# A change to a kernel

A Trainium2 kernel in raw Bass. Each change is traced through the code before it is run; then its result is given, and at the end why.

## The inputs

The reference program's inputs, by name, type and shape:

~~~text
L0_attn_a_x: float32 [8, 512, 256]
L0_attn_a_Wq: float32 [256, 1024]
L0_attn_a_Wk: float32 [256, 2048]
L0_attn_a_Wv: float32 [256, 2048]
L0_attn_a_Wb: float32 [256, 16]
L0_attn_a_Wa: float32 [256, 8]
L0_attn_a_A_log: float32 [8]
L0_attn_a_dt_bias: float32 [8]
L0_attn_a_conv_q_w: float32 [1024, 1, 4]
L0_attn_a_conv_k_w: float32 [2048, 1, 4]
L0_attn_a_conv_v_w: float32 [2048, 1, 4]
L0_attn_a_Wg: float32 [256, 1024]
L0_attn_a_norm_w: float32 [128]
L0_attn_a_Wo: float32 [1024, 256]
L0_attn_b_Wq: float32 [256, 2048]
L0_attn_b_Wk: float32 [256, 512]
L0_attn_b_Wv: float32 [256, 512]
L0_attn_b_Wg: float32 [2048, 4]
L0_attn_b_Wd: float32 [512, 4]
L0_attn_b_Wo: float32 [2048, 256]
L0_ffn_W1: float32 [512, 256]
L0_ffn_b1: float32 [512]
L0_ffn_W2: float32 [512, 512]
L0_ffn_b2: float32 [512]
L0_ffn_W3: float32 [256, 512]
L0_ffn_b3: float32 [256]
~~~

## The kernel

This version passes the check below. Parts that the changes do not touch are left out, as marked.

~~~python
from contextlib import ExitStack
import numpy as np
import concourse.bass as bass
from concourse import mybir
ACT = mybir.ActivationFunctionType
ALU = mybir.AluOpType
F32 = mybir.dt.float32
F32R = mybir.dt.float32r
AX_X = mybir.AxisListType.X
P = 128
B, L, D = 8, 512, 256
KD = D // P
TT = L // P
H = 8
NJ = 2
C = 64
# ... lines 17 to 23 left out
HKV, G = 4, 4
UNREACHED = 1.0e28
NLEV = 7
# ... lines 27 to 66 left out
        self.eng, self.sem, self.n, self.base = eng, sem, 0, 0
# ... lines 68 to 77 left out
def build_tables(nc, io, sems):
    BH = B * H
    with ExitStack() as ctx:
        def sb(name, shape, dtype=F32):
            return ctx.enter_context(nc.sbuf_tensor(name, shape, dtype))
# ... lines 83 to 87 left out
        heads = sb("t_heads", [C, 2 * H])
        x = sb("t_x", [P, TT, D])
        xn = sb("t_xn", [P, TT, D])
# ... lines 91 to 260 left out
NB = 6
def delta_rule(nc, io, sems):
    with ExitStack() as ctx:
        def sb(name, shape, dtype=F32):
            return ctx.enter_context(nc.sbuf_tensor(name, shape, dtype))
# ... lines 266 to 275 left out
        x_hi, x_lo = (sb(f"g_x_{i}", [P, KD, L], F32R) for i in ("hi", "lo"))
        w_hi, w_lo = (two(f"g_w_{i}", [P, KD, NB, P], F32R) for i in ("hi", "lo"))
# ... lines 278 to 296 left out
        U = two("g_U", [P, NC, P])
# ... lines 298 to 306 left out
        at = two("g_at", [P, NC, C])
# ... lines 308 to 317 left out
        on = sb("g_on", [P, TT, P])
        oT = sb("g_oT", [P, L])
# ... lines 320 to 345 left out
        def _(sp):
            sp.dma_start(const[:], io["consts"]).then_inc(s["d_const"], 16)
            sp.dma_start(norm_w[:], io["norm_w"]).then_inc(s["d_const"], 16)
            def store(u):
                sp.wait_ge(s["d_oT"], u + 1)
                sp.dma_start(io["oT_d"][bass.ds(u, 1)].rearrange("a p l -> p (a l)"), oT[:]).then_inc(s["d_store"], 16)
            def weights(h, par):
                for i, piece in enumerate((w_hi, w_lo)):
                    sp.dma_start(piece[par][:].rearrange("p k n c -> p (k n) c").bitcast(F32),
                                 io["ws_d"][bass.ds(h, 1), i:i + 1].rearrange("a i p n c -> p (a i n) c")).then_inc(s[f"d_w{par}"], 16)
                sp.dma_start(taps[par][:], io["taps"][bass.ds(h, 1)].rearrange("a p n t -> p (a n) t")).then_inc(s[f"d_w{par}"], 16)
# ... lines 357 to 368 left out
            with sp.Fori(0, B) as b:
                sp.wait_ge(s["d_xsplit"], 2 * b + 1)
                sp.dma_start(xT[:], io["xT_d"][bass.ds(b, 1)].rearrange("a p k l -> p (a k) l")).then_inc(s["d_xT"], 16)
# ... lines 372 to 379 left out
        def _(pe):
            M = nc.tensor
# ... lines 382 to 390 left out
            def transposes(bank, src, n, sem):
                dst = by_chunk(bank)
                for c in range(n):
                    mm = M.transpose(dst[:, c, :], src(c), ident)
                mm.then_inc(sem, 1)
# ... lines 396 to 415 left out
            def lev_un(u, l, hf):
                pe.wait_ge(s["d_nus"], NL2 * u + 2 * l + hf + 1)
                for c in range(HC):
                    rows = C if l == NLEV - 1 and c else P
                    mm = M.matmul(lev[hf][0:rows, c, 0:C], T[0:rows, hf * HC + c, 0:rows], nu[0:rows, hf * HC + c, :], start=True, stop=True)
                mm.then_inc(s["d_un"], 1)
            def lev_T(u, o, l, hf):
                pe.wait_ge(s["d_U"], NL2 * u + 1 + 2 * l + hf + 1)
                for c in range(HC):
                    rows = C if l == NLEV - 2 and c else P
                    mm = M.transpose(lev[hf][0:rows, c, 0:rows], U[o][0:rows, hf * HC + c, 0:rows], ident[0:rows, 0:rows])
                mm.then_inc(s["d_T"], 1)
            def chain_ks(u, par, c):
                pe.wait_ge(s["d_S"], (NC - 1) * u + c)
                M.matmul(chn[:, 0, :], knT[par][:, c, :], S[c % 2][:], start=True, stop=True).then_inc(s["d_ks"], 1)
            def chain_u(u, par, c):
# ... lines 432 to 436 left out
                M.matmul(chn[:, 1, :], U[par][:, c, :], bv[par][:, 0, :] if c == 0 else R[:], start=True, stop=True).then_inc(s["d_u"], 1)
            def chain_s(u, par, c, made):
# ... lines 439 to 444 left out
                if c < NC - 1:
                    M.matmul(chn[:, 2, :], kend[par][:, c, :], us[:], start=True, stop=True).then_inc(s["d_ds"], 1)
                dst = ob[(c % 2) * C:(c % 2 + 1) * C, c // 2, :]
# ... lines 448 to 457 left out
            def turn(u, par, pair, b, own=True, inverse=True):
                o = 1 - par
                made = u + 1 if inverse else u
                rows = lambda x: x[:].rearrange("p (c t) j -> p c (t j)", c=NC)
# ... lines 462 to 475 left out
                if own:
                    pe.wait_ge(s["d_gm"], u + 1)
                    pe.wait_ge(s["d_L"], 2 * u + 2)
                    M.matmul(dm_b[:], rep[:, 1, :], gsum[:, 1], start=True, stop=True).then_inc(s["d_dm"], 1)
# ... lines 480 to 482 left out
                if own:
                    M.matmul(dmt_b[:], rep[:, 2, :], gsum[:, 0], start=True, stop=True).then_inc(s["d_dm"], 1)
                for l in range(1, 5):
# ... lines 486 to 497 left out
                    if own and l == 1:
                        pe.wait_ge(s["d_exp"], 3 * u + 1)
                        M.matmul(gam_b[:], rep[:, 0, :], gsum[:, 0], start=True, stop=True).then_inc(s["d_dm"], 1)
# ... lines 501 to 552 left out
                if own:
                    pe.wait_ge(s["d_qsq"], u + 1)
                    pe.wait_ge(s["d_knT"], 2 * u + 2)
                    dst = by_chunk(kq_b, C)
# ... lines 557 to 559 left out
                    for hf in (0, 1):
                        dst = by_chunk(gram_b[hf])
# ... lines 562 to 575 left out
        def _(act):
            A = nc.scalar.activation
            def silu(u, n):
                act.wait_ge(s["d_conv"], 5 * u + 1 + n + 1)
                dst = {K0: kT[:, :, 0], K1: kT[:, :, 1], V0: vT[:, :, 0], V1: vT[:, :, 1], QB: qT[:]}[n]
                if n == QB:
                    act.wait_ge(s["d_qg"], u + 1)
                A(dst, conv[n % 2][:], ACT.Silu).then_inc(s["d_silu"], 1)
            def first_tap(u, par, n):
                act.wait_ge(s["d_silu"], 5 * u + max(n, 1))
                act.wait_ge(s["d_proj"], NB * u + 1 + n + 1)
                A(conv[n % 2][:], BANK[n][:], ACT.Copy, scale=taps[par][:, n, CONV - 1:CONV]).then_inc(s["d_tap"], 1)
            def copy_u(u, c):
                act.wait_ge(s["d_u"], NC * u + c + 1)
                A(us[:], chn[:, 1, :], ACT.Copy).then_inc(s["d_us"], 1)
            def copy_T(u, l, hf):
                act.wait_ge(s["d_T"], NT2 * u + 2 * l + hf + 1)
                if l == 0:
                    A(half(T, hf), lev[hf][:], ACT.Copy).then_inc(s["d_Tc"], 1)
                elif l == NLEV - 2:
                    A(half(T, hf)[0:C, :, 0:C], lev[hf][0:C, :, 0:C], ACT.Copy).then_inc(s["d_Tc"], 1)
                else:
                    A(blk(half(T, hf), l, 0), blk(lev[hf][:], l, 0), ACT.Copy).then_inc(s["d_Tc"], 1)
            def turn(u, par, pair=None, own=True, inverse=True):
# ... lines 600 to 605 left out
                if own:
                    act.wait_ge(s["d_dm"], 3 * u + 1)
                    A(dm[:].rearrange("p c n -> p (c n)"), dm_b[:], ACT.Exp).then_inc(s["d_exp"], 1)
                if inverse:
                    copy_T(u, 0, 1)
                if own:
                    act.wait_ge(s["d_dm"], 3 * u + 2)
                    A(dmt[:].rearrange("p c n -> p (c n)"), dmt_b[:], ACT.Exp).then_inc(s["d_exp"], 1)
                    first_tap(u, par, K1)
                for l in range(1, 5):
# ... lines 616 to 619 left out
                    if own and l == 1:
                        act.wait_ge(s["d_dm"], 3 * u + 3)
                        act.wait_ge(s["d_qg"], u + 1)
                        A(gam[:], gam_b[:], ACT.Exp).then_inc(s["d_exp"], 1)
# ... lines 624 to 643 left out
                A(osq[:], ob[:], ACT.Square).then_inc(s["d_osq"], 1)
                if own:
                    silu(u, QB)
                    act.wait_ge(s["d_kss"], u + 1)
                    A(ssd[:], ss[:], ACT.Sqrt).then_inc(s["d_ksd"], 1)
                    act.wait_ge(s["d_qtr"], u + 1)
                    A(sqq[:].rearrange("p m n -> p (m n)"), qtr_b[:], ACT.Square).then_inc(s["d_qsq"], 1)
                for hf in (0, 1):
                    if inverse:
                        copy_T(u, 5, hf)
                    if own:
                        act.wait_ge(s["d_kntr"], 2 * u + 1 + hf)
                        A(half(knT[par], hf), by_chunk(kntr_b[hf]), ACT.Copy).then_inc(s["d_knT"], 1)
                act.wait_ge(s["d_oden"], u + 1)
                A(osd[:], oden[:], ACT.Sqrt).then_inc(s["d_osd"], 1)
                if own:
                    act.wait_ge(s["d_proj"], NB * u + 1 + NB)
                    act.wait_ge(s["d_oT"], u + 2)
                    A(gate[par][:], BANK[GB][:], ACT.Silu).then_inc(s["d_gate"], 1)
# ... lines 663 to 670 left out
        def _(dve):
# ... lines 672 to 675 left out
            def convolve(u, par, n, first, last):
                y, x = conv[n % 2], BANK[n]
                for k in range(first, last):
# ... lines 679 to 681 left out
                    else:
                        dve.wait_ge(ch.sem, ch.base + conv_link[0])
# ... lines 684 to 695 left out
            def lev_add(u, o, l, hf):
                dst = blk(half(U[o], hf), l, 1)
                if l == 0:
# ... lines 699 to 701 left out
                    V.tensor_tensor(dst, dst, packed(half(nu, hf), l), ALU.add).then_inc(s["d_U"], 1)
                else:
                    dve.wait_ge(s["d_un"], NT2 * u + 2 * (l - 1) + hf + 1)
                    rows = C if l == NLEV - 1 else P
                    V.tensor_tensor(dst[0:rows], dst[0:rows], packed(lev[hf][:, :, 0:C], l)[0:rows], ALU.add).then_inc(s["d_U"], 1)
            def chain_R(u, par, c):
                dve.wait_ge(s["d_ks"], (NC - 1) * u + c)
                V.scalar_tensor_tensor(out=R[:], in0=chn[:, 0, :], scalar=ctab[par][:, 0, c:c + 1], in1=bv[par][:, c, :],
                                       op0=ALU.mult, op1=ALU.add).then_inc(s["d_R"], 1)
            def chain_S(u, par, c):
# ... lines 712 to 714 left out
                else:
                    ins = V.scalar_tensor_tensor(out=S[(c + 1) % 2][:], in0=S[c % 2][:], scalar=ctab[par][:, 1, c:c + 1], in1=chn[:, 2, :],
                                                 op0=ALU.mult, op1=ALU.add)
                ins.then_inc(s["d_S"], 1)
            def finish_a(u, par):
                dve.wait_ge(s["d_osq"], u + 1)
                ch.link(V.tensor_reduce(oss[:], osq[:], AX_X, ALU.add))
                V.scalar_tensor_tensor(out=oden[:], in0=oss[:], scalar=1.0 / P, in1=qden[par][:], op0=ALU.mult, op1=ALU.add).then_inc(s["d_oden"], 1)
# ... lines 723 to 726 left out
            def finish_c(u, par):
                dve.wait_ge(s["d_ot"], u + 1)
                dve.wait_ge(s["d_store"], 16 * u + 17)
                V.scalar_tensor_tensor(out=oT[:], in0=chn[:].rearrange("p m n -> p (m n)"), scalar=norm_w[:], in1=gate[par][:],
                                       op0=ALU.mult, op1=ALU.mult).then_inc(s["d_oT"], 1)
            def turn(u, par, pair=None, own=True, inverse=True, base=None):
                ch.turn(u * PER if base is None else base)
                o = 1 - par
                if own:
# ... lines 736 to 738 left out
                    ch.link(V.tensor_tensor(g_parts[C:P, :], g_low[par][C:P, :], g_parts[C:P, :], ALU.subtract))
# ... lines 740 to 801 left out
                if own:
                    dve.wait_ge(s["d_qsq"], u + 1)
                    ch.link(V.tensor_reduce(ssq[:], sqq[:], AX_X, ALU.add))
# ... lines 805 to 809 left out
                if own:
                    dve.wait_ge(s["d_kq"], u + 1)
                    dve.wait_ge(s["d_dp"], 2 * u + 2)
                    V.tensor_tensor(at[par][:], by_chunk(kq_b, C), dmt[:], ALU.mult).then_inc(s["d_at"], 1)
# ... lines 814 to 819 left out
            for t in (oT, knT[0], kend[0], bv[0], U[0], knT[1], kend[1], bv[1]):
# ... lines 821 to 825 left out
            with dve.Fori(0, B) as b:
# ... lines 827 to 832 left out
        def _(pool):
            G = nc.gpsimd
            def split_x(b):
# ... lines 836 to 839 left out
                G.tensor_tensor(flat(x_hi), flat(xT), one, ALU.mult).then_inc(s["d_xsplit"], 1)
                pool.wait_ge(s["d_xsplit"], 2 * b + 2)
                G.tensor_tensor(flat(x_lo), flat(xT), flat(x_hi), ALU.subtract).then_inc(s["d_xsplit"], 1)
# ... lines 843 to 862 left out
            for t in (U[1], Lm, T, at[0], at[1], qg[0], qg[1], gate[0], gate[1], ctab[0], ctab[1]):
# ... lines 864 to 874 left out
            with pool.Fori(0, B) as b:
# ... lines 876 to 880 left out
          "d_proj", "d_tap", "d_rep", "d_xsplit", "d_gm0", "d_gm", "d_dm", "d_exp", "d_conv", "d_silu", "d_gate", "d_ktr", "d_ksq", "d_kss", "d_ksd",
          "d_kn", "d_kntr", "d_knT", "d_qtr", "d_qsq", "d_vtr", "d_bv", "d_kq", "d_at", "d_gram", "d_L", "d_init", "d_dp",
          "d_kend", "d_qg", "d_nu", "d_nus", "d_un", "d_U", "d_T", "d_Tc",
          "d_ks", "d_R", "d_u", "d_us", "d_ds", "d_S", "d_o", "d_osq", "d_oden", "d_osd", "d_on", "d_ot", "d_oT", "d_dve"]
def feed_forward(nc, io, sems, p, src, dst, delta_out):
    with ExitStack() as ctx:
        def sb(name, shape, dtype=F32):
            return ctx.enter_context(nc.sbuf_tensor(f"{p}_{name}", shape, dtype))
        def ps(name, shape):
            return ctx.enter_context(nc.psum_tensor(f"{p}_{name}", shape, F32))
        def parts(name, shape):
            return tuple(sb(f"{name}_{i}", shape, F32R) for i in ("hi", "lo"))
        s = {n: sems[f"{p}_{n}"] for n in FFN_SEMS}
# ... lines 894 to 906 stand in the diff
        stats, mv, rstd, eps = sb("stats", [P, TT, 6]), sb("mv", [P, TT, 2]), sb("rstd", [P, TT]), sb("eps", [P, 1])
        mark, start = sb("mark", [P, 1]), sb("start", [P, 1])
# ... lines 909 to 922 stand in the diff
            with eng.Fori(0, (B - 4) // 2) as bp:
                for par in (1, 0):
                    body(bp * 2 + 2 - par, par, False, 2)
            body(B - 3, 1, False, 2)
            body(B - 2, 0, False, 1)
            body(B - 1, 1, False, 0)
        block = ctx.enter_context(nc.Block())
        @block.sync
# ... lines 931 to 973 stand in the diff
            def product(out, terms):
                n = 0
                for hi, lo, moving_hi, moving_lo in terms:
                    for a, c in ((hi, moving_hi), (lo, moving_hi), (hi, moving_lo)):
# ... lines 978 to 990 stand in the diff
                pe.wait_ge(s["xn"], b + 1)
                for k in range(KD):
                    for m in range(TT):
                        mm = M.transpose(xps[k][:, m * P:(m + 1) * P], xn[:, m, k * P:(k + 1) * P], ident[:])
                    mm.then_inc(s["tr"], 1)
            def layer_one(b, first):
                pe.wait_ge(s["x_hi"], KD * b + KD)
                pe.wait_ge(s["x_lo"], KD * b + KD)
                for n in range(N1):
                    if not first:
                        pe.wait_ge(s["h2v" if n % 2 else "h2a"], 2 * b - 2 + n // 2 + 1)
                    at = slice(n * P, (n + 1) * P)
                    product(hid[n][:], [(w1[0][:, k, at], w1[1][:, k, at], x_hi[:, k, :], x_lo[:, k, :]) for k in range(KD)]).then_inc(s["l1"], 1)
            def layer_two(n):
# ... lines 1005 to 1016 stand in the diff
                if first:
# ... lines 1018 to 1036 stand in the diff
            layer_three(B - 1)
        @block.scalar
        def _(act):
            A = nc.scalar.activation
            def norm(b):
                act.wait_ge(s["mv"], b + 1)
                A(rstd[:], mv[:, :, 1], ACT.Sqrt, bias=eps[:]).then_inc(s["std"], 1)
            def columns(b):
# ... lines 1045 to 1104 stand in the diff
            V = nc.vector
            ch = Chain(dve, s["dve"])
            ADD = 2 if delta_out else 0
            PER = TT + 1 + TT + ADD
            def norm(b, par):
                ch.turn(b * PER)
                dve.wait_ge(s[f"x{par}"], 8 * b - 8 * par + 16)
                for i in range(ADD):
                    dve.wait_ge(s["wo"], 2 * b + 1 + i)
                    t = x[par][:, 2 * i:2 * i + 2, :]
                    ch.link(V.tensor_tensor(t, t, wide[i][:], ALU.add))
                V.memset(mark[:], 0.0).then_inc(s["xin"], 1)
                for m in range(TT):
# ... lines 1118 to 1120 left out
                    ins = V.bn_aggr(mv[:, m, :], stats[:, m, :])
                ins.then_inc(s["mv"], 1)
                dve.wait_ge(s["std"], b + 1)
                ch.link(V.reciprocal(rstd[:], rstd[:]))
                for m in range(TT):
                    ch.link(V.tensor_scalar(xn[:, m, :], x[par][:, m, :], mv[:, m, 0:1], rstd[:, m:m + 1], ALU.subtract, ALU.mult))
                V.memset(mark[:], 0.0).then_inc(s["xn"], 1)
                assert ch.n == PER
            def columns(b):
                for k in range(KD):
                    dve.wait_ge(s["x_hi"], KD * b + k + 1)
                    V.tensor_tensor(x_lo[:, k, :], xps[k][:], x_hi[:, k, :], ALU.subtract).then_inc(s["x_lo"], 1)
            def relu(b, n, bias, done, free, first, sem):
# ... lines 1134 to 1140 stand in the diff
            def result(b, par):
                dve.wait_ge(s["xb"], b + 1)
                for i in (0, 1):
                    dve.wait_ge(s["l3"], 2 * b + 1 + i)
                    t = xb[par][:, 2 * i:2 * i + 2, :]
                    V.tensor_tensor(t, t, wide[i][:], ALU.add).then_inc(s["y"], 1)
# ... lines 1147 to 1175 stand in the diff
        @block.gpsimd
        def _(pool):
# ... lines 1178 to 1221 stand in the diff
        def sb(name, shape):
            return ctx.enter_context(nc.sbuf_tensor(f"a_{name}", shape, F32))
        def ps(name, shape):
            return ctx.enter_context(nc.psum_tensor(f"a_{name}", shape, F32))
        s = {n: sems[f"a_{n}"] for n in ATTN_SEMS}
        const = sb("const", [P, NCONST])
        cc = {k: const[:, lo:hi] for k, (lo, hi) in CONSTS.items()}
        ident = cc["ident"]
        NQ, NK = HKV * G, HKV
        GW = G * P + 2 * P
        SCALE = float(P) ** -0.5
        TAIL = TT - 1
        wqT, wvT = sb("wqT", [P, NQ, D]), sb("wvT", [P, NK, D])
# ... lines 1235 to 1237 left out
        wo = sb("wo", [P, G, D])
        xin, x, xn = sb("xin", [P, TT, D]), sb("x", [P, TT, D]), sb("xn", [P, TT, D])
# ... lines 1240 to 1244 left out
        bias = sb("bias", [P, TT, L])
# ... lines 1246 to 1248 left out
        low = [sb(f"low{i}", [P, TT]) for i in (0, 1)]
# ... lines 1250 to 1253 left out
        oT = sb("oT", [P, G, L])
# ... lines 1255 to 1261 left out
        first = [0, L, 2 * L - P, 3 * L - 3 * P]
        block = ctx.enter_context(nc.Block())
        def loop(eng, turn, before=None, after=None):
# ... lines 1265 to 1272 left out
            with eng.Fori(0, B - 1) as b:
                batch(b, False)
            batch(B - 1, True)
        @block.sync
        def _(sp):
            rows = lambda ap: ap.rearrange("a (m p) d -> p (a m) d", p=P)
            def load_x(b):
                sp.dma_start(xin[:], rows(io[src][bass.ds(b, 1)])).then_inc(s["xin"], 16)
            def load_w(n):
                sp.dma_start(w[:], io["w_groups"][bass.ds(n, 1)].rearrange("a p k n -> p (a k) n")).then_inc(s["w"], 16)
            def load_wo(n):
                sp.dma_start(wo[:], io["wo_b"][bass.ds(n * G * P, G * P)].rearrange("(g p) d -> p g d", p=P)).then_inc(s["wo"], 16)
# ... lines 1285 to 1291 left out
            def before(b, last):
                if not last:
                    sp.wait_ge(s["xn"], b + 1)
# ... lines 1295 to 1302 left out
            def after(b, last):
                sp.wait_ge(s["xadd"], 2 * HKV * b + 2 * HKV + 1)
                sp.dma_start(rows(io[dst][bass.ds(b, 1)]), x[:]).then_inc(s["out"], 16)
            loop(sp, turn, before, after)
            sp.wait_ge(s["out"], 16 * B + 1)
            sp.wait_ge(s["w"], 16 * B * HKV + 16)
            sp.wait_ge(s["wo"], 16 * B * HKV + 16)
        @block.tensor
        def _(pe):
            M = nc.tensor
            def pro_transposes(b):
                pe.wait_ge(s["xn"], b + 1)
                for k, bank in ((0, pa), (1, pb)):
                    for m in range(TT):
                        mm = M.transpose(bank[:, m * P:(m + 1) * P], xn[:, m, k * P:(k + 1) * P], ident)
                    mm.then_inc(s["tr"], 1)
            def pro_rows(b):
                pe.wait_ge(s["xTa"], b + 1)
                pe.wait_ge(s["xTv"], b + 1)
                for bank, wt in ((pa, wqg), (pb, wvd)):
                    for k in range(KD):
                        mm = M.matmul(bank[0:HKV, :], wt[:, k, :], xT[:, k, :], start=(k == 0), stop=(k == KD - 1))
                mm.then_inc(s["rows"], 1)
            def pro_spread(b, half):
# ... lines 1327 to 1331 left out
                for bank, n in ((pa, 2 * half), (pb, 2 * half + 1)):
                    M.matmul(bank[:], cc["pick_group"][0:HKV, n * P:(n + 1) * P], krow[:], start=True, stop=True).then_inc(s["spread"], 1)
            def query(t, g):
# ... lines 1335 to 1338 left out
                for k in range(KD):
                    mm = M.matmul(qbank(g)[:], w[:, k, g * P:(g + 1) * P], xT[:, k, :], start=(k == 0), stop=(k == KD - 1))
                mm.then_inc(s["q"], 1)
            def scores(t, g):
                pe.wait_ge(s["qT"], G * t + g + 1)
                for i in range(TT):
                    j = g * TT + i
                    pe.wait_ge(s["lg"], G * TT * t + max(j, 1))
                    M.matmul(sc[i % 2][:, 0:width(i)], qT[g % 2][:, i * P:(i + 1) * P], kT[:, 0:width(i)], start=True, stop=True).then_inc(s["sc"], 1)
            def flag_rows(t):
                pe.wait_ge(s["fl"], t + 1)
                pe.wait_ge(s["vt"], t + 1)
                for i in range(TAIL):
                    mm = M.transpose(pb[0:TAIL, i * P:(i + 1) * P], fl[:, i, :], ident)
                mm.then_inc(s["ftr"], 1)
            def turn_probs(t, g):
                pe.wait_ge(s["nrm"], G * t + g + 1)
                for k in range(TT):
                    bank, at = place[k]
                    for i in range(k, TT):
                        mm = M.transpose(tp[bank][:, at + (i - k) * P:at + (i - k + 1) * P], pr[g % 2][:, i, k * P:(k + 1) * P], ident)
                    if k != 2:
                        mm.then_inc(s["ptr"], 1)
            def values(t, g):
                pe.wait_ge(s["pta"], 2 * G * t + 2 * g + 2)
                pe.wait_ge(s["ptv"], G * t + g + 1)
                pe.wait_ge(s["oT"], G * t + g + 1)
                for k in range(TT):
                    M.matmul(out[:, k * P:L], v[:, k, :], pt[:, first[k]:first[k] + L - k * P], start=(k == 0), stop=False)
                if g == 0:
                    pe.wait_ge(s["frow"], t + 1)
                M.matmul(out[:, 0:TAIL * P], vtail[:], frow[:], start=False, stop=True).then_inc(s["pv"], 1)
            def turn(b, n, t, nxt):
                pe.wait_ge(s["w"], 16 * t + 16)
                pe.wait_ge(s["xadd"], 2 * t + 1)
                for k in range(KD):
                    mm = M.matmul(pa[:], w[:, k, G * P:(G + 1) * P], xT[:, k, :], start=(k == 0), stop=(k == KD - 1))
# ... lines 1376 to 1381 left out
                for m in range(TT):
                    for k in range(KD):
                        mm = M.matmul(pb[:, m * P:(m + 1) * P], xT[:, k, m * P:(m + 1) * P], w[:, k, (G + 1) * P:GW], start=(k == 0), stop=(k == KD - 1))
# ... lines 1385 to 1387 left out
                for m in range(1, TT):
                    mm = M.matmul(pb[0:TAIL, 0:P], cc["tails"][:, m * TAIL:(m + 1) * TAIL], v[:, m, :], start=(m == 1), stop=(m == TT - 1))
# ... lines 1390 to 1411 left out
                pe.wait_ge(s["wo"], 16 * t + 16)
                pe.wait_ge(s["oT"], G * t + G + 1)
                for bank, ms in ((pa, (0, 1)), (pb, (2, 3))):
                    for j, m in enumerate(ms):
                        for g in range(G):
                            mm = M.matmul(bank[:, j * D:(j + 1) * D], oT[:, g, m * P:(m + 1) * P], wo[:, g, :], start=(g == 0), stop=(g == G - 1))
# ... lines 1418 to 1433 left out
        def _(act):
            A = nc.scalar.activation
            def pro_std(b):
                act.wait_ge(s["mv"], b + 1)
                A(rstd[:], mv[:, :, 1], ACT.Sqrt, bias=eps[:]).then_inc(s["std"], 1)
            def pro_columns(b):
                act.wait_ge(s["tr"], 2 * b + 1)
                A(xT[:, 0, :], pa[:], ACT.Copy).then_inc(s["xTa"], 1)
            def pro_gate(b):
                act.wait_ge(s["gc"], b + 1)
                A(sig[:], sig[:], ACT.Exp, scale=-1.0).then_inc(s["sig"], 1)
            def pro_keep(b):
                for half in (0, 1):
                    act.wait_ge(s["spread"], 4 * b + 2 * half + 1)
                    A(kb[:, 2 * half, :], pa[:], ACT.Copy).then_inc(s["kba"], 1)
# ... lines 1449 to 1453 left out
            def evac(t, g):
                act.wait_ge(s["ptr"], 3 * G * t + 3 * g + 2)
                A(pt[:, first[1]:first[2]], tp[1][:, 0:L - P], ACT.Copy).then_inc(s["pta"], 1)
                act.wait_ge(s["ptr"], 3 * G * t + 3 * g + 3)
                A(pt[:, first[2]:first[2] + 3 * P], tp[2][:, 0:3 * P], ACT.Copy).then_inc(s["pta"], 1)
            def head_out(t, g):
                act.wait_ge(s["pv"], G * t + g + 1)
                A(oT[:, g, :], out[:], ACT.Copy).then_inc(s["oT"], 1)
            def turn(b, n, t, nxt):
# ... lines 1463 to 1465 left out
                A(v[:], pb[:].rearrange("p (m d) -> p m d", m=TT), ACT.Copy).then_inc(s["v"], 1)
                evac(t, 0)
                act.wait_ge(s["vtp"], t + 1)
                A(vtail[:], pb[0:TAIL, 0:P], ACT.Copy).then_inc(s["vt"], 1)
# ... lines 1470 to 1495 left out
        def _(dve):
# ... lines 1497 to 1500 left out
            def pro_norm(b):
# ... lines 1502 to 1513 left out
                V.memset(mark[:, G * TT + 1:G * TT + 2], 0.0).then_inc(s["xn"], 1)
            def pro_columns(b):
                dve.wait_ge(s["tr"], 2 * b + 2)
                V.tensor_copy(xT[:, 1, :], pb[:]).then_inc(s["xTv"], 1)
            def pro_bias(b):
                pch.turn(b * PRO, 2 * TT + 1)
                dve.wait_ge(s["rows"], b + 1)
# ... lines 1521 to 1527 left out
                V.scalar_tensor_tensor(out=krow[:], in0=brow[:], scalar=1.0 / SCALE, in1=pen[:], op0=ALU.mult, op1=ALU.add).then_inc(s["krow"], 1)
# ... lines 1529 to 1535 left out
            def logits(t, g):
                for i in range(TT):
                    dve.wait_ge(s["sc"], G * TT * t + g * TT + i + 1)
                    V.memset(mark[:, g * TT + i:g * TT + i + 1], 0.0)
                    V.tensor_tensor_reduce(pr[g % 2][:, i, 0:width(i)], sc[i % 2][:, 0:width(i)], bias[:, i, 0:width(i)],
                                           -SCALE, 3.0e38, ALU.add, ALU.min, low[g % 2][:, i:i + 1]).then_inc(s["lg"], 1)
# ... lines 1542 to 1553 left out
            def turn(b, n, t, nxt):
# ... lines 1555 to 1591 left out
                for i, bank in enumerate((pa, pb)):
                    dve.wait_ge(s["y"], 2 * t + 1 + i)
                    xi = x[:, 2 * i:2 * i + 2, :]
                    V.tensor_tensor(xi, xi, bank[:].rearrange("p (m d) -> p m d", m=2), ALU.add).then_inc(s["xadd"], 1)
# ... lines 1596 to 1609 left out
        def _(pool):
# ... lines 1611 to 1617 left out
            def before(b, last):
                pool.wait_ge(s["xin"], 16 * b + 16)
                pool.wait_ge(s["out"], 16 * b + 1)
                Gp.tensor_tensor(x[:], xin[:], start[:, 0:1].unsqueeze(2).to_broadcast([P, TT, D]), ALU.add).then_inc(s["xc"], 1)
# ... lines 1622 to 1633 left out
STAGES = [
    (T_SEMS, build_tables),
    (D_SEMS, delta_rule),
    ([f"f_{n}" for n in FFN_SEMS], lambda nc, io, sems: feed_forward(nc, io, sems, "f", "x", "x1_d", True)),
    ([f"a_{n}" for n in ATTN_SEMS], lambda nc, io, sems: attention(nc, io, sems, "x1_d", "x2_d")),
    ([f"h_{n}" for n in FFN_SEMS], lambda nc, io, sems: feed_forward(nc, io, sems, "h", "x2_d", "out", False)),
]
def build(nc, io):
    for names, stage in STAGES:
        with ExitStack() as ctx:
            sems = {n: ctx.enter_context(nc.semaphore(n)) for n in names}
            stage(nc, io, sems)
            if stage is not STAGES[-1][1]:
                with nc.Block() as block:
                    @block.sync
                    def _(sp):
                        for sem in sems.values():
                            sp.sem_clear(sem)
def kernel(**inputs):
# ... lines 1653 to 1658 left out
    def heads(w):
        n = w.shape[1] // (H * P)
        return w.reshape(KD, P, n, H, P).transpose(3, 1, 0, 2, 4)
# ... lines 1662 to 1684 left out
    io = {k: nc.dram_tensor(k, v.shape, mybir.dt.from_np(v.dtype), kind="ExternalInput").ap() for k, v in arrays.items()}
    io["xT_d"] = nc.dram_tensor("xT_d", (B, P, KD, L), F32).ap()
    io["ws_d"] = nc.dram_tensor("ws_d", (H + 1, 2, P, KD * NB, P), F32).ap()
    io["tab_d"] = nc.dram_tensor("tab_d", (B, H, P, 5 * NC), F32).ap()
    io["oT_d"] = nc.dram_tensor("oT_d", (B * H + 3, P, L), F32).ap()
    io["x1_d"] = nc.dram_tensor("x1_d", (B, L, D), F32).ap()
    io["x2_d"] = nc.dram_tensor("x2_d", (B, L, D), F32).ap()
    io["out"] = nc.dram_tensor("out", (B, L, D), F32, kind="ExternalOutput").ap()
# ... lines 1693 to 1695 left out
~~~

## The check

Each version is built for the chip and then run in the instruction-level simulator with its race detector on. The run must end, and the outputs must be finite and agree with the reference within bounds. A version can fail by a data race, a semaphore race, a deadlock, NaN or inf, wrong values, a read of memory that it has not written, or a refusal by the build. The simulator fills memory that was never written with NaN and refuses most reads of bytes that still belong to an earlier tile.

## Change 1, to the kernel above

~~~diff
--- before.py
+++ after.py
@@ -894,13 +894,11 @@
         ident = sb("ident", [P, P])
         F1, F2 = io["w1T"].shape[1], io["w2T"].shape[1]
         N1, N2 = F1 // P, F2 // P
-        raw_a = sb("raw_a", [P, max(N1 * F2, H * D)])
-        raw_1, raw_3 = sb("raw_1", [P, KD * F1]), sb("raw_3", [P, N2 * D])
-        w1, w2, w3 = parts("w1", [P, KD, F1]), parts("w2", [P, N1, F2]), parts("w3", [P, N2, D])
+        raw_1, raw_2 = sb("raw_1", [P, KD * F1]), sb("raw_2", [P, N1 * F2])
+        w1, w2, w3 = parts("w1", [P, KD, F1]), parts("w2", [P, N1, F2]), sb("w3", [P, N2, D])
         b1, b2, b3 = sb("b1", [P, N1]), sb("b2", [P, N2]), sb("b3", [P, D])
-        wo = parts("wo", [P, H, D]) if delta_out else None
-        oT = sb("oT", [P, H, L]) if delta_out else None
-        o_hi, o_lo = parts("o", [P, H, L]) if delta_out else (None, None)
+        wo = sb("wo", [P, H, D]) if delta_out else None
+        oT = [sb(f"oT{i}", [P, H, L]) for i in (0, 1)] if delta_out else None
         x = [sb(f"x{i}", [P, TT, D]) for i in (0, 1)]
         xb = [sb(f"xb{i}", [P, TT, D]) for i in (0, 1)]
         xn = sb("xn", [P, TT, D])
@@ -909,14 +907,14 @@
         x_hi, x_lo = parts("xT", [P, KD, L])
         hs = sb("hs", [P, N1, L])
         h1_hi, h1_lo = parts("h1", [P, N1, L])
-        h2_hi, h2_lo = parts("h2", [P, N2, L])
+        h2 = sb("h2", [P, N2, L])
         wide = [ps(f"wide{i}", [P, 2, D]) for i in (0, 1)]
         xps = [ps(f"xps{i}", [P, L]) for i in (0, 1)]
         hid = [ps(f"hid{i}", [P, L]) for i in range(4)]
         rows = lambda ap: ap.rearrange("a (m p) d -> p (a m) d", p=P)
         flat = lambda t: t[:].rearrange("p k n -> p (k n)")
         assert N1 == N2 == 4
-        weights = ([(wo, raw_a, "wo_in")] if delta_out else []) + [(w1, raw_1, "w1_in"), (w2, raw_a, "w2_in"), (w3, raw_3, "w3_in")]
+        weights = [(w1, raw_1, "w1_in"), (w2, raw_2, "w2_in")]
         READY = {name: i + 1 for i, (_, _, name) in enumerate(weights)}
         def turns(eng, body):
             body(0, 0, True, 2)
@@ -931,43 +929,41 @@
         def _(sp):
             def load(b, par):
                 sp.dma_start(x[par][:], rows(io[src][bass.ds(b, 1)])).then_inc(s[f"x{par}"], 16)
-            def load_heads(b):
-                sp.dma_start(oT[:], io["oT_d"][bass.ds(b * H + 3, H)].rearrange("h p l -> p h l")).then_inc(s["oT"], 16)
+            def load_heads(b, par):
+                sp.dma_start(oT[par][:], io["oT_d"][bass.ds(b * H + 3, H)].rearrange("h p l -> p h l")).then_inc(s[f"oT{par}"], 16)
             def store(b, par):
                 sp.wait_ge(s["y"], 2 * b + 3)
-                sp.dma_start(rows(io[dst][bass.ds(b, 1)]), xb[par][:]).then_inc(s["out"], 16)
+                sp.dma_start(rows(io[dst][bass.ds(b, 1)]), xb[par][:]).then_inc(s[f"out{par}"], 16)
             def rows_of(name):
                 return io[name].rearrange("(k p) n -> p k n", p=P)
             load(0, 0)
             if delta_out:
-                sp.dma_start(raw_a[:, 0:H * D].rearrange("p (h d) -> p h d", h=H), rows_of("wo_a")).then_inc(s["wo_in"], 16)
-                load_heads(0)
+                sp.dma_start(wo[:], rows_of("wo_a")).then_inc(s["wo_in"], 16)
+                load_heads(0, 0)
             sp.dma_start(ident[:], io["consts"][:, CONSTS["ident"][0]:CONSTS["ident"][1]]).then_inc(s["id"], 16)
             sp.dma_start(raw_1[:].rearrange("p (k n) -> p k n", k=KD), rows_of("w1T")).then_inc(s["w1_in"], 16)
             sp.dma_start(b1[:], io["b1"]).then_inc(s["bias"], 16)
             sp.dma_start(b2[:], io["b2"]).then_inc(s["bias"], 16)
             sp.dma_start(b3[:], io["b3"].partition_broadcast(P)).then_inc(s["bias"], 16)
             load(1, 1)
-            sp.dma_start(raw_3[:].rearrange("p (k n) -> p k n", k=N2), rows_of("w3T")).then_inc(s["w3_in"], 16)
+            sp.dma_start(raw_2[:].rearrange("p (k n) -> p k n", k=N1), rows_of("w2T")).then_inc(s["w2_in"], 16)
+            sp.dma_start(w3[:], rows_of("w3T")).then_inc(s["w3_in"], 16)
             if delta_out:
-                sp.wait_ge(s["w_lo"], READY["wo_in"])
-            sp.dma_start(raw_a[:, 0:N1 * F2].rearrange("p (k n) -> p k n", k=N1), rows_of("w2T")).then_inc(s["w2_in"], 16)
-            if delta_out:
-                sp.wait_ge(s["o_lo"], H)
-                load_heads(1)
+                load_heads(1, 1)
             def turn(b, par, first, more):
                 if more == 2:
                     sp.wait_ge(s["xb"], b + 1)
                     sp.wait_ge(s["xn"], b + 1)
                     load(b + 2, par)
                     if delta_out:
-                        sp.wait_ge(s["o_lo"], H * b + 2 * H)
-                        load_heads(b + 2)
+                        sp.wait_ge(s["wo"], 2 * b + 2)
+                        load_heads(b + 2, par)
                 if not first:
                     store(b - 1, 1 - par)
             turns(sp, turn)
             store(B - 1, 1)
-            sp.wait_ge(s["out"], 16 * B)
+            sp.wait_ge(s["out0"], 8 * B)
+            sp.wait_ge(s["out1"], 8 * B)
         @block.tensor
         def _(pe):
             M = nc.tensor
@@ -978,13 +974,17 @@
                         mm = M.matmul(out, a, c, start=(n == 0), stop=(n == 3 * len(terms) - 1))
                         n += 1
                 return mm
-            def project_out(b, first):
-                pe.wait_ge(s["o_lo"], H * b + H)
+            def single(out, terms):
+                for i, (a, c) in enumerate(terms):
+                    mm = M.matmul(out, a, c, start=(i == 0), stop=(i == len(terms) - 1))
+                return mm
+            def project_out(b, par, first):
+                pe.wait_ge(s[f"oT{par}"], 8 * b - 8 * par + 16)
                 for m in range(TT):
                     if not first and m % 2 == 0:
                         pe.wait_ge(s["y"], 2 * b - 2 + m // 2)
                     at = slice(m * P, (m + 1) * P)
-                    mm = product(wide[m // 2][:, m % 2, :], [(o_hi[:, h, at], o_lo[:, h, at], wo[0][:, h, :], wo[1][:, h, :]) for h in range(H)])
+                    mm = single(wide[m // 2][:, m % 2, :], [(oT[par][:, h, at], wo[:, h, :]) for h in range(H)])
                     if m % 2:
                         mm.then_inc(s["wo"], 1)
             def turn_rows(b):
@@ -1005,12 +1005,13 @@
                 at = slice(n * P, (n + 1) * P)
                 product(hid[n][:], [(w2[0][:, k, at], w2[1][:, k, at], h1_hi[:, k, :], h1_lo[:, k, :]) for k in range(N1)]).then_inc(s["l2"], 1)
             def layer_three(b):
-                pe.wait_ge(s["h2_lo"], N2 * b + N2)
+                pe.wait_ge(s["h2a"], 2 * b + 2)
+                pe.wait_ge(s["h2v"], 2 * b + 2)
                 if not delta_out:
                     pe.wait_ge(s["y"], 2 * b + 1)
                 for m in range(TT):
                     at = slice(m * P, (m + 1) * P)
-                    mm = product(wide[m // 2][:, m % 2, :], [(h2_hi[:, k, at], h2_lo[:, k, at], w3[0][:, k, :], w3[1][:, k, :]) for k in range(N2)])
+                    mm = single(wide[m // 2][:, m % 2, :], [(h2[:, k, at], w3[:, k, :]) for k in range(N2)])
                     if m % 2:
                         mm.then_inc(s["l3"], 1)
             def turn(b, par, first, more):
@@ -1018,19 +1019,20 @@
                     pe.wait_ge(s["w_lo"], READY["w1_in"])
                 layer_one(b, first)
                 if first:
-                    pe.wait_ge(s["w_lo"], READY["w3_in"])
+                    pe.wait_ge(s["w_lo"], READY["w2_in"])
+                    pe.wait_ge(s["w3_in"], 16)
                 else:
                     layer_three(b - 1)
                 if more and delta_out:
-                    project_out(b + 1, first)
+                    project_out(b + 1, 1 - par, first)
                 pe.wait_ge(s["h1_lo"], N1 * b + N1)
                 for n in range(N2):
                     if more and n == N2 - 1:
                         turn_rows(b + 1)
                     layer_two(n)
             if delta_out:
-                pe.wait_ge(s["w_lo"], READY["wo_in"])
-                project_out(0, True)
+                pe.wait_ge(s["wo_in"], 16)
+                project_out(0, 0, True)
             pe.wait_ge(s["id"], 16)
             turn_rows(0)
             turns(pe, turn)
@@ -1045,60 +1047,34 @@
                 for k in range(KD):
                     act.wait_ge(s["tr"], KD * b + k + 1)
                     A(x_hi[:, k, :], xps[k][:], ACT.Copy).then_inc(s["x_hi"], 1)
-            def heads(b, hs_):
-                for h in hs_:
-                    A(o_hi[:, h, :], oT[:, h, :], ACT.Copy).then_inc(s["o_hi"], 1)
             def relu(b, n, bias, done, free, first, sem):
                 act.wait_ge(s[done], 4 * b + n + 1)
                 if not first:
                     act.wait_ge(s[free[0]], 4 * b + free[1] + n + 1)
-                A(hs[:, n, :], hid[n][:], ACT.Relu, bias=bias[:, n:n + 1]).then_inc(s[sem], 1)
+                A((h2 if done == "l2" else hs)[:, n, :], hid[n][:], ACT.Relu, bias=bias[:, n:n + 1]).then_inc(s[sem], 1)
             def high(b, n, hi, have, sem):
                 act.wait_ge(s[have], 2 * b + n // 2 + 1)
                 A(hi[:, n, :], hs[:, n, :], ACT.Copy).then_inc(s[sem], 1)
             def turn(b, par, first, more):
                 for n in (0, 2):
-                    relu(b, n, b1, "l1", ("h2_lo", -4), first, "h1a")
+                    relu(b, n, b1, "l1", ("h1_lo", -4), first, "h1a")
                     high(b, n + 1, h1_hi, "h1v", "h1ah")
-                split = delta_out and more == 2
-                if split:
-                    act.wait_ge(s["oT"], 16 * b + 48)
-                    act.wait_ge(s["wo"], 2 * b + 4)
-                    heads(b + 2, (0, 1))
                 if more:
                     norm(b + 1)
-                relu(b, 0, b2, "l2", ("h1_lo", 0), False, "h2a")
-                if split:
-                    heads(b + 2, (2, 3))
-                high(b, 1, h2_hi, "h2v", "h2ah")
-                if split:
-                    heads(b + 2, (4, 5))
-                relu(b, 2, b2, "l2", ("h1_lo", 0), False, "h2a")
-                if split:
-                    heads(b + 2, (6, 7))
+                relu(b, 0, b2, "l2", None, True, "h2a")
+                relu(b, 2, b2, "l2", None, True, "h2a")
                 if more:
                     columns(b + 1)
-                high(b, 3, h2_hi, "h2v", "h2ah")
             act.wait_ge(s["eps"], 1)
             def split(i):
                 pair, raw, name = weights[i]
                 act.wait_ge(s[name], 16)
                 A(flat(pair[0]), raw[:, 0:pair[0].shape[1] * pair[0].shape[2]], ACT.Copy).then_inc(s["w_hi"], 1)
             split(0)
-            if delta_out:
-                act.wait_ge(s["oT"], 16)
-                heads(0, range(H))
-                split(1)
             norm(0)
             columns(0)
-            for i in range(2 if delta_out else 1, len(weights)):
-                split(i)
+            split(1)
             act.wait_ge(s["bias"], 48)
-            if delta_out:
-                act.wait_ge(s["oT"], 32)
-                act.wait_ge(s["wo"], 2)
-                act.wait_ge(s["o_lo"], H)
-                heads(1, range(H))
             turns(act, turn)
         @block.vector
         def _(dve):
@@ -1134,7 +1110,7 @@
                 dve.wait_ge(s[done], 4 * b + n + 1)
                 if not first:
                     dve.wait_ge(s[free[0]], 4 * b + free[1] + n + 1)
-                V.tensor_scalar(hs[:, n, :], hid[n][:], bias[:, n:n + 1], 0.0, ALU.add, ALU.max).then_inc(s[sem], 1)
+                V.tensor_scalar((h2 if done == "l2" else hs)[:, n, :], hid[n][:], bias[:, n:n + 1], 0.0, ALU.add, ALU.max).then_inc(s[sem], 1)
             def high(b, n, hi, have, sem):
                 dve.wait_ge(s[have], 2 * b + n // 2 + 1)
                 V.tensor_copy(hi[:, n, :], hs[:, n, :]).then_inc(s[sem], 1)
@@ -1147,29 +1123,24 @@
             def turn(b, par, first, more):
                 for n in (0, 2):
                     high(b, n, h1_hi, "h1a", "h1vh")
-                    relu(b, n + 1, b1, "l1", ("h2_lo", -4), first, "h1v")
+                    relu(b, n + 1, b1, "l1", ("h1_lo", -4), first, "h1v")
                 if not first:
                     result(b - 1, 1 - par)
                 if more:
                     norm(b + 1, 1 - par)
-                high(b, 0, h2_hi, "h2a", "h2vh")
-                relu(b, 1, b2, "l2", ("h1_lo", 0), False, "h2v")
-                high(b, 2, h2_hi, "h2a", "h2vh")
+                relu(b, 1, b2, "l2", None, True, "h2v")
                 if more:
                     columns(b + 1)
-                relu(b, 3, b2, "l2", ("h1_lo", 0), False, "h2v")
+                relu(b, 3, b2, "l2", None, True, "h2v")
             def split(i):
                 pair, raw, _ = weights[i]
                 dve.wait_ge(s["w_hi"], i + 1)
                 V.tensor_tensor(flat(pair[1]), raw[:, 0:pair[0].shape[1] * pair[0].shape[2]], flat(pair[0]), ALU.subtract).then_inc(s["w_lo"], 1)
             dve.wait_ge(s["eps"], 1)
             split(0)
-            if delta_out:
-                split(1)
             norm(0, 0)
             columns(0)
-            for i in range(2 if delta_out else 1, len(weights)):
-                split(i)
+            split(1)
             dve.wait_ge(s["bias"], 48)
             turns(dve, turn)
             result(B - 1, 1)
@@ -1178,44 +1149,24 @@
             G = nc.gpsimd
             G.memset(eps[:], LN_EPS).then_inc(s["eps"], 1)
             G.memset(start[:], 0.0).then_inc(s["y"], 1)
-            def heads(b, hs_):
-                for h in hs_:
-                    pool.wait_ge(s["o_hi"], H * b + h + 1)
-                    G.tensor_tensor(o_lo[:, h, :], oT[:, h, :], o_hi[:, h, :], ALU.subtract).then_inc(s["o_lo"], 1)
             def low(b, n, hi, lo, have, sem):
                 pool.wait_ge(s[have[n % 2]], 2 * b + n // 2 + 1)
                 G.tensor_tensor(lo[:, n, :], hs[:, n, :], hi[:, n, :], ALU.subtract).then_inc(s[sem], 1)
             def keep(b, par, first):
                 pool.wait_ge(s["xin"], b + 1)
                 if not first:
-                    pool.wait_ge(s["out"], 16 * b - 16)
+                    pool.wait_ge(s[f"out{par}"], 8 * b - 8 * par)
                 G.tensor_tensor(xb[par][:], x[par][:], b3[:].unsqueeze(1).to_broadcast([P, TT, D]), ALU.add).then_inc(s["xb"], 1)
             def turn(b, par, first, more):
                 for n in range(N1):
                     low(b, n, h1_hi, h1_lo, ("h1vh", "h1ah"), "h1_lo")
                 if more:
                     keep(b + 1, 1 - par, first)
-                split = delta_out and more == 2
-                second = lambda n: low(b, n, h2_hi, h2_lo, ("h2vh", "h2ah"), "h2_lo")
-                if split:
-                    heads(b + 2, (0, 1, 2, 3))
-                second(0)
-                if split:
-                    heads(b + 2, (4, 5))
-                second(1)
-                if split:
-                    heads(b + 2, (6, 7))
-                second(2)
-                second(3)
-            if delta_out:
-                heads(0, range(H))
             pool.wait_ge(s["bias"], 48)
             keep(0, 0, True)
-            if delta_out:
-                heads(1, range(H))
             turns(pool, turn)
-FFN_SEMS = ["x0", "x1", "oT", "id", "bias", "wo_in", "w1_in", "w2_in", "w3_in", "w_hi", "w_lo", "o_hi", "o_lo", "y", "out", "wo", "xn", "tr",
-            "x_hi", "x_lo", "l1", "l2", "l3", "h1a", "h1v", "h1ah", "h1vh", "h1_lo", "h2a", "h2v", "h2ah", "h2vh", "h2_lo",
+FFN_SEMS = ["x0", "x1", "oT0", "oT1", "id", "bias", "wo_in", "w1_in", "w2_in", "w3_in", "w_hi", "w_lo", "y", "out0", "out1", "wo", "xn", "tr",
+            "x_hi", "x_lo", "l1", "l2", "l3", "h1a", "h1v", "h1ah", "h1vh", "h1_lo", "h2a", "h2v",
             "mv", "std", "xin", "xb", "eps", "dve"]
 def attention(nc, io, sems, src, dst):
     with ExitStack() as ctx:
~~~

### Trace

1. Hunks in order.
 - Buffers: raw_a, raw_3, o_hi/o_lo, and the pairs for w3, wo and h2 go. raw_2, single F32 w3, wo and h2, and oT[0..1] appear.
 - `weights` holds w1 and w2 only.
 - SP: wo and w3 load directly; load_heads takes a parity and increments oT0/oT1; store increments out0/out1.
 - PE: new `single`. project_out waits on oT{par}, layer_three on h2a/h2v.
 - ACT and DVE: the l2 relu writes h2 and loses its free wait. The l1 relu waits on h1_lo with offset -4 instead of h2_lo. Head and h2 splits go; split(1) moves.
 - Pool: heads and the h2 lows go; keep waits on out{par}.
 - FFN_SEMS: o_hi, o_lo, h2ah, h2vh, h2_lo are dropped; oT and out are split in two.

2. Space and legality. F1 = F2 = 512 from `N1 == N2 == 4`. raw_2 is 8 KiB, as raw_a was, and two oT of 16 KiB replace o_hi/o_lo. The old oT (16 KiB), raw_3, half of w3, half of wo and one h2 go, so the total shrinks. `single` uses F32 for both operands: oT with wo, h2 with w3. The output `wide[m // 2][:, m % 2, :]` is 256 fp32 within a 2 KiB bank. F32 matmul operands already occur in the kernel (T and nu). Each group finishes before the next start flag in its bank, so clearing the bits harms no open sum.

3. First writers. wo: `sp.dma_start(wo[:], rows_of("wo_a"))`, shape [128, 8, 256]; PE waits wo_in 16. w3: a DMA of [128, 4, 256]; PE in turn 0 waits w3_in 16 before any layer_three. raw_1 and raw_2: ACT waits w1_in/w2_in, and DVE follows through w_hi 1 and 2. PE waits w_lo 1, then READY["w2_in"] = 2. All read bytes are written.

4. oT parity. The wait is 8b - 8par + 16: b=0 gives 16, b=1 par=1 gives 16, b=4 gives 48, b=7 par=1 gives 64. Loads on oT0 are batches 0, 2, 4, 6, so batch 4 is the third load, 48. Turn b calls `project_out(b + 1, 1 - par, first)`, with par the parity of b: body(0,0), loop pairs 1,2 and 3,4, then 5, 6, 7. Could load_heads(b+2, par) overwrite oT[par] under project_out(b)? SP waits wo >= 2b+2, both increments of project_out(b), which came after the earlier DMA's full count. Only one DMA per semaphore is in flight. The last load is batch 7, in turn 5, and project_out(7) waits for it.

5. out0/out1. keep(2,0) waits out0 >= 16, store(0). keep(3,1) waits 24-8 = 16 on out1, store(1). keep(7,1) waits 48, the third odd store (5). Store(2) needs y from result(2), which needs keep(2), hence out0 16 already; no two DMAs share one count. The final waits are 64 each, for four stores each, so the last stores are down before the clears.

6. hs reuse. Does an l1 relu overwrite hs[n] while it is still read? It waits h1_lo >= 4b-4+n+1, which is low(b-1, n) on Pool. For b=1, n=0 that is 1; for b=7, n=3 it is 28. low(n) itself waited for h1vh/h1ah, so the high copy has read as well. Since h2 results no longer touch hs, no other reader exists.

7. h1_hi/h1_lo reuse, where the old h2_lo wait may have been protective. Layer_two(b-1, 3) reads all k. DVE high(b,0) comes after DVE relu(b-1, 3), which waited l2 >= 4b. ACT high(b,1) waits h1v >= 2b+1, produced by a DVE relu issued after that same wait. Pool low waits h1vh or h1ah, which descend from those. All writers are behind l2 = 4b.

8. h2 reuse without a free wait. ACT relu(b, 0) writes h2[:,0] after l2 >= 4b+1 only. Layer_three(b-1) reads h2 and sits on PE before `layer_two` of turn b. The Trainium skill (TensorE: Matmul & The Clock Gate) states that matmuls start and complete in program order and that an increment on a later one covers earlier ones. So l2 >= 4b+1 implies layer_three(b-1) is finished. DVE relu(b,1) additionally follows result(b-1), which waited for l3. Closed for b=1 and b=7 alike.

9. Readers of h2. layer_three(b) waits h2a >= 2b+2 and h2v >= 2b+2. ACT gives n=0,2 and DVE n=1,3, two each per batch; at b=7 both reach 16. Layer_one(b)'s waits 2b-2+n//2+1 still show that the hid[n] evacuation is done. Layer_two still waits h1_lo 4b+4, after every l1 relu.

10. wide banks. project_out(b+1) waits y >= 2b + m//2: with the start increment, result(b-1) yields 2b and 2b+1, matching banks 0 and 1. In turn 0 no y wait exists, but turn_rows(0) waited xn 1, after norm(0) read wide. Layer_three(b-1) likewise follows turn_rows(b). For the h stage, y >= 2b-1 for layer_three(b-1) means result(b-2) has finished.

11. Prologue progress. SP issues its loads with no waits. PE project_out(0) needs wo_in and oT0 only. ACT split(0) needs w1_in, DVE split(0) needs w_hi 1. DVE norm(0) gets x0 and wo, gives mv; ACT norm(0) gives std; xn reaches PE, tr reaches ACT columns, and then split(1) runs on both. Pool keep(0) needs bias and xin 1. No cycle.

12. Progress in turn b. PE: layer_one, layer_three(b-1), project_out(b+1), layer_two 0-2, turn_rows(b+1), layer_two 3. DVE: l1 relus, result(b-1), norm(b+1), relu 1, columns, relu 3. ACT: l1 work, norm(b+1), relus 0 and 2, columns. ACT needs l2 4b+3 before columns, and PE supplies it ahead of turn_rows. xn(b+2) needs wo, issued before layer_two. DVE columns need x_hi, available after ACT relu 2. SP in turn b waits xb b+1, xn b+1, wo 2b+2, all from earlier work, then stores after result(b-1). Pool keep(b+1) needs that store. No ring forms; at b=7 the `more` parts drop out.

13. A slip in step 12: the wait before turn_rows(b+1) is xn >= b+2 as a count, for batch b+1; norm(b+1) delivers it. The argument stands.

14. Values and names. The l2 relu writes full F32 h2, and wo/w3 products use unsplit F32, so nothing is dropped from the sums. `free=None` is never indexed because first is True. No printed use of a removed semaphore remains. The riskiest new access is ACT's write of h2[:,0,:] over layer_three(b-1), closed by `act.wait_ge(s[done], 4 * b + n + 1)` with PE's in-order completion. The forecast is a pass.

Verdict before the run: it passes the check (chance of passing: 91 in 100).

### Result

The version passed the check. It also gave the right result on a Trainium2 chip.

## Why change 1 passed

A near version failed with a semaphore race:

~~~text
SemaphoreRace: SP (I-3450) increments semaphore 196:f_out from 80 to 96 and is not ordered after Pool (I-5080)'s wait for it >= 80, which can be met by SP (I-3448) (incremented it to 80) and also by this update: on hardware the wait may pass after either.
~~~

From that version to this one:

~~~diff
--- before.py
+++ after.py
@@ -934,5 +934,5 @@
             def store(b, par):
                 sp.wait_ge(s["y"], 2 * b + 3)
-                sp.dma_start(rows(io[dst][bass.ds(b, 1)]), xb[par][:]).then_inc(s["out"], 16)
+                sp.dma_start(rows(io[dst][bass.ds(b, 1)]), xb[par][:]).then_inc(s[f"out{par}"], 16)
             def rows_of(name):
                 return io[name].rearrange("(k p) n -> p k n", p=P)
@@ -963,5 +963,6 @@
             turns(sp, turn)
             store(B - 1, 1)
-            sp.wait_ge(s["out"], 16 * B)
+            sp.wait_ge(s["out0"], 8 * B)
+            sp.wait_ge(s["out1"], 8 * B)
         @block.tensor
         def _(pe):
@@ -1155,5 +1156,5 @@
                 pool.wait_ge(s["xin"], b + 1)
                 if not first:
-                    pool.wait_ge(s["out"], 16 * b - 16)
+                    pool.wait_ge(s[f"out{par}"], 8 * b - 8 * par)
                 G.tensor_tensor(xb[par][:], x[par][:], b3[:].unsqueeze(1).to_broadcast([P, TT, D]), ALU.add).then_inc(s["xb"], 1)
             def turn(b, par, first, more):
@@ -1165,5 +1166,5 @@
             keep(0, 0, True)
             turns(pool, turn)
-FFN_SEMS = ["x0", "x1", "oT0", "oT1", "id", "bias", "wo_in", "w1_in", "w2_in", "w3_in", "w_hi", "w_lo", "y", "out", "wo", "xn", "tr",
+FFN_SEMS = ["x0", "x1", "oT0", "oT1", "id", "bias", "wo_in", "w1_in", "w2_in", "w3_in", "w_hi", "w_lo", "y", "out0", "out1", "wo", "xn", "tr",
             "x_hi", "x_lo", "l1", "l2", "l3", "h1a", "h1v", "h1ah", "h1vh", "h1_lo", "h2a", "h2v",
             "mv", "std", "xin", "xb", "eps", "dve"]
~~~

The riskiest place is the store count that Pool's `keep` waits on. In the near version every store incremented one `s["out"]`. `keep(6)` waited for 16*6-16 = 80 (stores 0 to 4), and store(5) takes the count from 80 to 96, exactly the message's pair.

Store(5) runs in SP's turn 6, where `more` is 1, so the `xb` wait is skipped. It waits only for y >= 13, from result(5), which needs keep(5). Nothing orders it after keep(6), nor after store(4)'s increment, since keep(5) waited only for 64 (stores 0 to 3).

In the kernel before the change, the DVE l1 relus of turn 6 waited on `("h2_lo", -4)`. Pool makes those increments after keep(6), and result(5) follows the relus. The change replaces that wait with `h1_lo`, which Pool produces before keep(6).

`s[f"out{par}"]` with `8 * b - 8 * par` restores the order. keep(6) waits for out0 >= 48 (stores 0, 2, 4). The next out0 increment is store(6), which needs y >= 15 from result(6), and that needs xb >= 7, keep(6) itself. keep(7) and store(7) pair likewise on out1.

The rule behind the message: a later increment that could also meet a wait must be ordered after that wait or after the increments the wait counted. The DMA skill page gives the chip reason: DMAs sharing a semaphore can fill each other's count.

The trace in hindsight. The forecast was right. Step 5 decided it: store(2) needs result(2) and so keep(2), "no two DMAs share one count". The same chain holds for store(6) after keep(6) at out0 48 and store(7) after keep(7) at out1 48. It did not notice that the removed `h2_lo` wait had carried this order under a single `out`; steps 6 to 8 examine that removal only for buffers.

Step 2's "F32 matmul operands already occur in the kernel (T and nu)" rests on declarations that are left out. The passes in simulator and on chip settle the doubts on space, F32 operands, h2 reuse and progress.

To carry over. When a change removes a wait between compute engines, check whether it also kept a later DMA's increment behind an earlier wait on a shared count. Test the last turns, where guarded waits drop out, and with one semaphore per buffer follow the next increment back to that wait or to the increments it counted.
